# A change to a kernel

A Trainium2 kernel in Tile. Each change is traced through the code before it is run; then its result is given, and at the end why.

## The inputs

From the reference program:

~~~python
kernel_name = 'mk_flamingo_gated_d1_seqx_r4_957b65'
~~~

The reference program's inputs, by name, type and shape:

~~~text
x: float32 [4, 512, 512]
ctx_2048: float32 [4, 1601, 512]
g_xattn: float32 [1]
g_ffn: float32 [1]
L0_xattn_q_w: float32 [512, 512]
L0_xattn_q_b: float32 [512]
L0_xattn_k_w: float32 [512, 512]
L0_xattn_k_b: float32 [512]
L0_xattn_v_w: float32 [512, 512]
L0_xattn_v_b: float32 [512]
L0_xattn_k_img_w: float32 [512, 512]
L0_xattn_k_img_b: float32 [512]
L0_xattn_v_img_w: float32 [512, 512]
L0_xattn_v_img_b: float32 [512]
L0_xattn_o_w: float32 [512, 512]
L0_xattn_o_b: float32 [512]
L0_xattn_norm_q_w: float32 [512]
L0_xattn_norm_k_w: float32 [512]
L0_xattn_norm_k_img_w: float32 [512]
L0_ffn_w_gate: float32 [512, 8]
L0_ffn_w_gate_up: float32 [8, 512, 512]
L0_ffn_w_down: float32 [8, 256, 512]
L0_ffn_w_sh_gate_up: float32 [512, 2048]
L0_ffn_w_sh_down: float32 [1024, 512]
~~~

## The kernel

This version passes the check below. Parts that the changes do not touch are left out, as marked.

~~~python
import math
from contextlib import ExitStack
import concourse.bass as bass
import concourse.tile as tile
from concourse import mybir
from concourse.masks import make_identity
from concourse._compat import with_exitstack
F32 = mybir.dt.float32
FPR = mybir.dt.float32r
BF16 = mybir.dt.bfloat16
I32 = mybir.dt.int32
AF = mybir.ActivationFunctionType
ALU = mybir.AluOpType
AX = mybir.AxisListType
PSUM = bass.MemoryType.PSUM
DRAM = bass.MemoryType.DRAM
P = 128
B, L, D = 4, 512, 512
T = B * L
NH, HD = 16, 32
NTXT, NIMG = 1344, 257
NK = NTXT + NIMG
NCC = D // P
NG = 4
# ... lines 25 to 40 stand in the diff
def flamingo_block(ctx: ExitStack, tc: tile.TileContext, a: dict, out: bass.AP, dbg=None):
    nc = tc.nc
    const = ctx.enter_context(tc.tile_pool(name="const", bufs=1))
    dram = ctx.enter_context(tc.tile_pool(name="dram", bufs=1, space=DRAM))
    idf = const.tile([P, P], F32, name="idf")
    make_identity(nc, idf)
    idr = const.tile([P, P], FPR, name="idr")
# ... lines 48 to 57 stand in the diff
        return t
    def split_weight(pool, stage, ap, name, tag=None, cols=D):
        n = ap.shape[1]
        h = pool.tile([P, n, cols], FPR, name=name + "h", tag=(tag or name) + "h")
        l = pool.tile([P, n, cols], FPR, name=name + "l", tag=(tag or name) + "l")
        for c in range(n):
            raw = stage.tile([P, cols], F32, name=f"{name}raw{c}", tag="wraw")
            nc.sync.dma_start(raw, ap[:, c, :])
# ... lines 66 to 122 stand in the diff
        l = wp.tile([P, NCC, P], FPR, name=f"cl{name}", tag="cl")
        nc.sync.dma_start(raw[:, :, :m], ap)
        nc.gpsimd.tensor_scalar(h[:, :, :m], raw[:, :, :m], 1.0, 0.0, ALU.mult, ALU.add)
        nc.vector.tensor_sub(l[:, :, :m], raw[:, :, :m], bc(h[:, :, :m]))
        return h, l
    def layernorm(wp, dst, src, name):
        st = wp.tile([P, 6], F32, name=f"bs{name}", tag="bs")
        mv = wp.tile([P, 2], F32, name=f"mv{name}", tag="mv")
        nc.vector.bn_stats(st, src)
# ... lines 132 to 348 stand in the diff
    NF = FS // P
    Xn = dram.tile([T, D], F32, name="Xn")
    Acc = dram.tile([T, D], F32, name="Acc")
    Xs = dram.tile([NB * P, D], F32, name="Xs")
    Ys = dram.tile([NB * P, D], F32, name="Ys")
    rt = ctx.enter_context(tc.tile_pool(name="rt", bufs=1))
    logits = rt.tile([P, NT, NE], F32, name="logits")
    def tanh_gate(ap, name):
        g = rt.tile([P, 1], F32, name=name)
        nc.gpsimd.dma_start(g, ap.partition_broadcast(P))
        nc.scalar.activation(g, g, AF.Tanh)
        return g
    gx = tanh_gate(a["gx"], "gx")
    gf = tanh_gate(a["gf"], "gf")
    with ExitStack() as s:
        w2 = s.enter_context(tc.tile_pool(name="w2", bufs=1))
        wp = s.enter_context(tc.tile_pool(name="wp2", bufs=2))
        stg = s.enter_context(tc.tile_pool(name="stg2", bufs=2))
        cp = s.enter_context(tc.tile_pool(name="cp", bufs=1))
        cp2 = s.enter_context(tc.tile_pool(name="cp2", bufs=2))
        psp = s.enter_context(tc.tile_pool(name="ps2", bufs=8, space=PSUM))
        zero = w2.tile([P, D], F32, name="zero")
        nc.gpsimd.memset(zero, 0.0)
        for i in range(NB):
            nc.gpsimd.dma_start(Xs[i * P:(i + 1) * P, :], zero)
        Wo = split_weight(w2, stg, a["wo"], "wo")
        Wg = split_weight(w2, stg, a["wg"], "wg", cols=NE)
        Wgu = (w2.tile([P, NCC, 2 * FS], FPR, name="wguh"), w2.tile([P, NCC, 2 * FS], FPR, name="wgul"))
        for j in range(4):
            for c in range(NCC):
                raw = stg.tile([P, D], F32, name=f"wgur{j}_{c}", tag="wraw")
                f = slice(j * D, (j + 1) * D)
                nc.sync.dma_start(raw, a["wsgu"][:, c, f])
                nc.gpsimd.tensor_scalar(Wgu[0][:, c, f], raw, 1.0, 0.0, ALU.mult, ALU.add)
                nc.vector.tensor_sub(Wgu[1][:, c, f], raw, bc(Wgu[0][:, c, f]))
        Wd = split_weight(w2, stg, a["wsd"], "wsd")
        bo = bcast_row(w2, a["bo"], "bo")
        for ch in range(NT // CH):
            xh = cp2.tile([P, NCC, CH * P], FPR, name=f"xh{ch}", tag="xh")
            xl = cp2.tile([P, NCC, CH * P], FPR, name=f"xl{ch}", tag="xl")
            x2 = []
            for k in range(CH):
                t = ch * CH + k
                b, q0 = t // 4, (t % 4) * P
                h, l = load_split(wp, Ad[b].rearrange("(c p) q -> p c q", p=P)[:, :, q0:q0 + P], P, f"o{t}")
                po = psp.tile([P, D], F32, name=f"po{t}", tag="ps")
                mm3(po, h, l, Wo[0], Wo[1], P)
                xt = wp.tile([P, D], F32, name=f"x2i{t}", tag="x2i")
                nc.sync.dma_start(xt, a["x"][t * P:(t + 1) * P, :])
                ob = wp.tile([P, D], F32, name=f"ob{t}", tag="ob")
                nc.vector.tensor_add(ob, po, bo)
                xr = cp2.tile([P, D], F32, name=f"x2{t}", tag=f"x2_{k}")
                nc.vector.scalar_tensor_tensor(xr, ob, gx, xt, ALU.mult, ALU.add)
                x2.append(xr)
                xn = wp.tile([P, D], F32, name=f"xn2{t}", tag="xn2")
                layernorm(wp, xn, xr, f"m{t}")
                nc.sync.dma_start(Xn[t * P:(t + 1) * P, :], xn)
                pt = psp.tile([P, NCC, P], F32, name=f"mt{t}", tag="ps")
                for c in range(NCC):
                    nc.tensor.transpose(pt[:, c, :], xn[:, c * P:(c + 1) * P], idf)
                f = slice(k * P, (k + 1) * P)
                nc.scalar.copy(xh[:, :, f], pt)
                nc.vector.tensor_sub(xl[:, :, f], pt, bc(xh[:, :, f]))
            pl = psp.tile([NE, CH * P], F32, name=f"pl{ch}", tag="ps")
            for c in range(NCC):
                nc.tensor.matmul(pl, Wg[0][:, c, :], xh[:, c, :], start=(c == 0), stop=False)
                nc.tensor.matmul(pl, Wg[1][:, c, :], xh[:, c, :], start=False, stop=False)
                nc.tensor.matmul(pl, Wg[0][:, c, :], xl[:, c, :], start=False, stop=(c == NCC - 1))
            ls = wp.tile([NE, CH * P], F32, name=f"ls{ch}", tag="ls")
            nc.vector.tensor_copy(ls, pl)
            pl2 = psp.tile([P, CH, NE], F32, name=f"plt{ch}", tag="ps")
            for k in range(CH):
                nc.tensor.transpose(pl2[:, k, :], ls[:, k * P:(k + 1) * P], idf[:NE, :NE])
            nc.vector.tensor_copy(logits[:, ch * CH:(ch + 1) * CH, :], pl2)
            ah = cp.tile([P, NF, CH * P], FPR, name=f"ah{ch}", tag="ah")
            al = cp.tile([P, NF, CH * P], FPR, name=f"al{ch}", tag="al")
            for j in range(NF):
                pp2 = []
                for u in range(2):
                    pg = psp.tile([P, CH * P], F32, name=f"pg{ch}_{j}_{u}", tag="ps")
                    f = slice(u * FS + j * P, u * FS + (j + 1) * P)
                    for c in range(NCC):
                        nc.tensor.matmul(pg, Wgu[0][:, c, f], xh[:, c, :], start=(c == 0), stop=False)
                        nc.tensor.matmul(pg, Wgu[1][:, c, f], xh[:, c, :], start=False, stop=False)
                        nc.tensor.matmul(pg, Wgu[0][:, c, f], xl[:, c, :], start=False, stop=(c == NCC - 1))
                    pp2.append(pg)
                sg = wp.tile([P, CH * P], F32, name=f"sg{ch}_{j}", tag="sg")
                nc.scalar.activation(sg, pp2[0], AF.Silu)
                ac = wp.tile([P, CH * P], F32, name=f"ac{ch}_{j}", tag="ac")
                nc.vector.tensor_mul(ac, sg, pp2[1])
                nc.gpsimd.tensor_scalar(ah[:, j, :], ac, 1.0, 0.0, ALU.mult, ALU.add)
                nc.vector.tensor_sub(al[:, j, :], ac, bc(ah[:, j, :]))
            for k in range(CH):
                t = ch * CH + k
                py = psp.tile([P, D], F32, name=f"py{t}", tag="ps")
                mm3(py, ah[:, :, k * P:(k + 1) * P], al[:, :, k * P:(k + 1) * P], Wd[0], Wd[1], P, n=NF)
                acc = wp.tile([P, D], F32, name=f"acc{t}", tag="acc")
                nc.vector.scalar_tensor_tensor(acc, py, gf, x2[k], ALU.mult, ALU.add)
                nc.sync.dma_start(Acc[t * P:(t + 1) * P, :], acc)
    with ExitStack() as s:
        w3 = s.enter_context(tc.tile_pool(name="w3", bufs=1))
        rp = s.enter_context(tc.tile_pool(name="rp", bufs=1))
        bp = s.enter_context(tc.tile_pool(name="bp", bufs=3))
        psp = s.enter_context(tc.tile_pool(name="ps3", bufs=2, space=PSUM))
        We = w3.tile([P, NE, 6, D], F32, name="we")
        for e in range(NE):
            nc.sync.dma_start(We[:, e, 0:NCC, :], a["wgu"][e])
            nc.sync.dma_start(We[:, e, NCC:, :], a["wd"][e])
# ... lines 457 to 463 left out
        nc.vector.tensor_sub(ex, top, top[:, :, 0:1].broadcast_to(shp))
        nc.scalar.activation(ex, ex, AF.Exp)
        z = rp.tile([P, NT], F32, name="z")
        nc.vector.tensor_reduce(z, ex, AX.X, ALU.add)
        nc.vector.reciprocal(z, z)
        nc.vector.tensor_mul(ex, ex, z.unsqueeze(2).broadcast_to(shp))
# ... lines 470 to 472 left out
        nc.vector.tensor_scalar(z2, z2, gf, None, ALU.mult)
        wt = rp.tile([P, NT, 2], F32, name="wt")
        nc.vector.tensor_mul(wt, ex[:, :, 0:2], z2.unsqueeze(2).broadcast_to([P, NT, 2]))
        lane = rp.tile([P, NE], F32, name="lane")
        nc.gpsimd.iota(lane, pattern=[[1, NE]], base=0, channel_multiplier=0, allow_small_or_imprecise_dtypes=True)
# ... lines 478 to 480 left out
        lane_b = lane.unsqueeze(1).broadcast_to(shp)
        for k in range(2):
            nc.vector.tensor_tensor(hot[k], lane_b, idxf[:, :, k:k + 1].broadcast_to(shp), ALU.is_equal)
        mask = rp.tile(shp, F32, name="mask")
        nc.vector.tensor_add(mask, hot[0], hot[1])
        ones = rp.tile([P, P], F32, name="ones")
        nc.gpsimd.memset(ones, 1.0)
        before = rp.tile([P, P], F32, name="before")
        nc.gpsimd.affine_select(before, ones, pattern=[[1, P]], compare_op=ALU.is_gt, fill=0.0, base=0, channel_multiplier=-1)
        pr = psp.tile([P, NT, NE], F32, name="pr", tag="px")
        nc.tensor.matmul(pr, before, mask, start=True, stop=True)
        pn = psp.tile([P, NT, NE], F32, name="pn", tag="px")
        nc.tensor.matmul(pn, ones, mask, start=True, stop=True)
# ... lines 494 to 526 left out
        for t in range(NT):
            xn = bp.tile([P, D], F32, name=f"xs{t}", tag="xs")
# ... lines 529 to 532 left out
        for i in range(NB):
            xb = bp.tile([P, D], F32, name=f"xb{i}", tag="xb")
            nc.sync.dma_start(xb, Xs[i * P:(i + 1) * P, :])
            pt = psp.tile([P, NCC, P], F32, name=f"bt{i}", tag="pt")
            for c in range(NCC):
                nc.tensor.transpose(pt[:, c, :], xb[:, c * P:(c + 1) * P], idf)
            xt = bp.tile([P, NCC, P], F32, name=f"xbt{i}", tag="xbt")
# ... lines 540 to 549 left out
            pa = psp.tile([P, 2, P], F32, name=f"bat{i}", tag="pt")
            for c in range(2):
                nc.tensor.transpose(pa[:, c, :], ac[:, c * P:(c + 1) * P], idf)
            at = bp.tile([P, 2, P], F32, name=f"bact{i}", tag="bact")
# ... lines 554 to 560 left out
        for t in range(NT):
            acc = bp.tile([P, D], F32, name=f"fa{t}", tag="fa")
            nc.sync.dma_start(acc, Acc[t * P:(t + 1) * P, :])
            for k in range(2):
# ... lines 565 to 569 left out
                acc = r
            nc.sync.dma_start(out[t * P:(t + 1) * P, :], acc)
_W = dict(wq="q_w", wk="k_w", wv="v_w", wki="k_img_w", wvi="v_img_w", wo="o_w")
_V = dict(bq="q_b", bk="k_b", bv="v_b", bki="k_img_b", bvi="v_img_b", bo="o_b",
          nq="norm_q_w", nk="norm_k_w", nki="norm_k_img_w")
# ... lines 575 to 585 left out
    a["ctx_txt"] = tiles(ctx[:, NIMG:].reshape(B * NTXT, D))
    a["ctx_img"] = tiles(ctx[:, :2 * P].reshape(B * 2 * P, D))
# ... lines 588 to 615 left out
~~~

## The check

Each version is built for the chip and then run in the instruction-level simulator with its race detector on. The run must end, and the outputs must be finite and agree with the reference within bounds. A version can fail by a data race, a semaphore race, a deadlock, NaN or inf, wrong values, a read of memory that it has not written, or a refusal by the build. The simulator fills memory that was never written with NaN and refuses most reads of bytes that still belong to an earlier tile. Tile gives a tile its slot at its first write; tiles of one tag take their slots in the order in which the code first writes them, while other ready work may be reordered; a deadlock over slots is found when the kernel is built. The race detector takes semaphore waits and drains, with what follows from them, as order. Queue order serves between TensorE's matmuls and transposes, except in the row-tile case below; on another engine it does not order a compute instruction's write after an earlier compute instruction's read, whatever the distance. It also counts as data races, when nothing orders them, two engines on one PSUM bank and 32-partition quadrant, reads included; two matmuls from different row tiles of one tiling mode into one bank and quadrant; and two Pool instructions in which different Q7 cores both read or both write the same 16 partitions, the cores being counted from each operand's start partition. A wait on an engine's compute instruction covers its earlier compute instructions. Most reads of SBUF or PSUM bytes last written under another tensor's name are refused, padding included.

## Change 1, to the kernel above

~~~diff
--- before.py
+++ after.py
@@ -25,16 +25,18 @@
 NE, FI, FS = 8, 256, 1024
 QEPS, LEPS = 1e-6, 1e-5
 HALF = 336
+LAST = [11, 21, 32, 42]
+NP = [2] * 16
+P_BUFS = 12
 KT = [(i * P, min(P, NK - i * P)) for i in range((NK + P - 1) // P)]
 def bc(ap):
     return ap.bitcast(F32)
 def merge(*streams):
-    live = [[iter(g), n, 0] for g, n in streams if n > 0]
+    live = [[iter(g), n, 0.0, lo, hi] for g, n, lo, hi in streams if n > 0]
     while live:
-        s = min(live, key=lambda e: (e[2] + 1) / e[1])
+        s = min(live, key=lambda e: e[3] + (e[4] - e[3]) * e[2] / e[1])
         try:
-            next(s[0])
-            s[2] += 1
+            s[2] += next(s[0])
         except StopIteration:
             live.remove(s)
 @with_exitstack
@@ -48,10 +50,427 @@
     nc.vector.tensor_copy(idr, idf)
     mhalf = const.tile([P, 1], F32, name="mhalf")
     nc.gpsimd.memset(mhalf, -0.5)
+    ones = const.tile([P, HD], F32, name="ones")
+    nc.gpsimd.memset(ones, 1.0)
     Kd = [dram.tile([2, D, NK], F32, name=f"Kd{b}") for b in range(B)]
     Vd = [dram.tile([NK, D], F32, name=f"Vd{b}") for b in range(B)]
     Qd = [dram.tile([2, D, L], F32, name=f"Qd{b}") for b in range(B)]
     Ad = [dram.tile([D, L], F32, name=f"Ad{b}") for b in range(B)]
+    def split(h, l, src, heng=None, leng=None):
+        nc.gpsimd.tensor_scalar(h, src, 1.0, 0.0, ALU.mult, ALU.add)
+        (leng or nc.vector).tensor_sub(l, src, bc(h))
+    def mm3(ps, xh, xl, w, m, n=NCC, step=3):
+        for c in range(n):
+            wh, wl = w[c]
+            nc.tensor.matmul(ps, xh[:, c, :m], wh, start=(c == 0), stop=False)
+            nc.tensor.matmul(ps, xh[:, c, :m], wl, start=False, stop=False)
+            nc.tensor.matmul(ps, xl[:, c, :m], wh, start=False, stop=(c == n - 1))
+            yield 648.0
+    def run(g):
+        for _ in g:
+            pass
+    with ExitStack() as s:
+        sb = s.enter_context(tc.tile_pool(name="sb", bufs=1))
+        ps = s.enter_context(tc.tile_pool(name="ps", bufs=1, space=PSUM))
+        BUFS = dict(cr=2, ch=2, cl=2, kf=2, kn=2, kh=2, kl=2, vf=2, sq=1, p=P_BUFS, qst=2, vg=2, cs=1, jk=2,
+                    st=2, s=3, av=1, m=2, at=2, fin=3, x=2)
+        def tl(pool, shape, dt, name, tag):
+            return pool.tile(shape, dt, name=name, tag=tag, bufs=BUFS.get(tag, 2))
+        def row(dst, ap):
+            nc.gpsimd.dma_start(dst, ap.partition_broadcast(P))
+        def load_weight(ap, name, place):
+            w = []
+            for c in range(NCC):
+                raw = tl(sb, [P, D], F32, f"{name}r{c}", "cr")
+                nc.sync.dma_start(raw, ap[:, c, :])
+                h, l = place(c)
+                split(h, l, raw)
+                w.append((h, l))
+            return w
+        NKS = 8
+        vec = sb.tile([P, 3, D], F32, name="vec", tag="vec")
+        bk, bv, nk = (vec[:, i, :] for i in range(3))
+        def in_slots(name, tags):
+            ts = [tl(sb, [P, 4, D], FPR, f"{name}{i}", t) for i, t in enumerate(tags)]
+            return lambda c: (ts[0][:, c, :], ts[1][:, c, :])
+        kslot = {}
+        def in_kst(base):
+            def place(c):
+                r = []
+                for j in range(2):
+                    n = base + 2 * c + j
+                    if n // 3 not in kslot:
+                        kslot[n // 3] = tl(sb, [P, 3, D], FPR, f"wi{n // 3}", f"K{n // 3}")
+                    r.append(kslot[n // 3][:, n % 3, :])
+                return r
+            return place
+        def in_p(name):
+            def place(c):
+                return [tl(sb, [P, D], FPR, f"{name}{c}_{j}", "p") for j in range(2)]
+            return place
+        for t in [f"K{i}" for i in range(NKS)] + ["W0", "W1", "W2", "W3", "vec", "veca", "vecq"]:
+            BUFS[t] = 1
+        def kv_load(ap, m, name):
+            raw = tl(sb, [P, NCC, P], F32, f"cr{name}", "cr")
+            h = tl(sb, [P, NCC, P], FPR, f"ch{name}", "ch")
+            l = tl(sb, [P, NCC, P], FPR, f"cl{name}", "cl")
+            nc.sync.dma_start(raw[:, :, :m], ap)
+            split(h[:, :, :m], l[:, :, :m], raw[:, :, :m])
+            return h, l
+        def proj_norm(xhl, m, W, bias, name, ptag):
+            pk = tl(ps, [P, D], F32, f"pk{name}", ptag)
+            yield from mm3(pk[:m], *xhl, W, m)
+            kf = tl(sb, [P, D], F32, f"kf{name}", "kf")
+            nc.vector.tensor_add(kf[:m], pk[:m], bias[:m])
+            yield 50.0
+            sq = tl(sb, [P, D], BF16, f"sq{name}", "sq")
+            ss = tl(sb, [P, 3], F32, f"ss{name}", "ss")
+            nc.scalar.activation(sq[:m], kf[:m], AF.Square, accum_out=ss[:m, 0:1])
+            yield 50.0
+            nc.gpsimd.tensor_scalar(ss[:m, 1:2], ss[:m, 0:1], 1.0 / D, QEPS, ALU.mult, ALU.add)
+            nc.gpsimd.tensor_tensor(ss[:m, 2:3], ss[:m, 1:2], mhalf[:m], ALU.pow)
+            return kf, ss
+        def norm_store(kf, ss, m, wnorm, dests, name, ptag):
+            kn = tl(sb, [P, D], F32, f"kn{name}", "kn")
+            nc.vector.scalar_tensor_tensor(kn[:m], kf[:m], ss[:m, 2:3], wnorm[:m], ALU.mult, ALU.mult)
+            yield 50.0
+            pt = tl(ps, [P, NCC, P], F32, f"pt{name}", ptag)
+            for c in range(NCC):
+                nc.tensor.transpose(pt[:, c, :m], kn[:m, c * P:(c + 1) * P], idf[:m, :m])
+            kh = tl(sb, [P, NCC, P], FPR, f"kh{name}", "kh")
+            kl = tl(sb, [P, NCC, P], FPR, f"kl{name}", "kl")
+            nc.scalar.copy(kh[:, :, :m], pt[:, :, :m])
+            yield 430.0
+            nc.vector.tensor_sub(kl[:, :, :m], pt[:, :, :m], bc(kh[:, :, :m]))
+            for dst, d0, s0, n in dests:
+                for i, src in ((0, kh), (1, kl)):
+                    nc.sync.dma_start(
+                        dst[i].rearrange("(c p) k -> p c k", p=P)[:, :, d0:d0 + n],
+                        bc(src[:, :, s0:s0 + n]))
+            yield 50.0
+        def v_project(xhl, m, W, bias, dests, name, ptag):
+            pv = tl(ps, [P, D], F32, f"pv{name}", ptag)
+            yield from mm3(pv[:m], *xhl, W, m)
+            vf = tl(sb, [P, D], F32, f"vf{name}", "vf")
+            nc.vector.tensor_add(vf[:m], pv[:m], bias[:m])
+            for dst, d0, s0, n in dests:
+                nc.sync.dma_start(dst[d0:d0 + n, :], vf[s0:s0 + n, :])
+            yield 50.0
+        def layernorm(dst, src, name):
+            st = tl(sb, [P, 6], F32, f"bs{name}", "bs")
+            mv = tl(sb, [P, 4], F32, f"mv{name}", "mv")
+            nc.vector.bn_stats(st, src)
+            nc.vector.bn_aggr(mv[:, 0:2], st)
+            yield 50.0
+            nc.gpsimd.tensor_scalar(mv[:, 2:3], mv[:, 1:2], 1.0, LEPS, ALU.mult, ALU.add)
+            nc.gpsimd.tensor_tensor(mv[:, 3:4], mv[:, 2:3], mhalf, ALU.pow)
+            yield 50.0
+            nc.vector.tensor_scalar(dst, src, mv[:, 0:1], mv[:, 3:4], ALU.subtract, ALU.mult)
+        class KV:
+            def __init__(self, ap, m, name, wk_, wv_, vecs, dk, dv, tags=("m", "m", "m")):
+                self.__dict__.update(ap=ap, m=m, name=name, wk=wk_, wv=wv_, vecs=vecs, dk=dk, dv=dv, tags=tags)
+            def prepare(self):
+                self.x = kv_load(self.ap, self.m, self.name)
+                yield 0.0
+            def multiply(self):
+                self.kf = yield from proj_norm(self.x, self.m, self.wk, self.vecs[0], "k" + self.name, self.tags[0])
+                yield from v_project(self.x, self.m, self.wv, self.vecs[1], self.dv, "v" + self.name, self.tags[1])
+            def finish(self):
+                yield from norm_store(*self.kf, self.m, self.vecs[2], self.dk, "k" + self.name, self.tags[2])
+        class Q:
+            def __init__(self, t, w, vecs, tags):
+                self.__dict__.update(t=t, w=w, vecs=vecs, tags=tags)
+            def prepare(self):
+                t = self.t
+                xt = tl(sb, [P, D], F32, f"x{t}", "x")
+                nc.sync.dma_start(xt, a["x"][t * P:(t + 1) * P, :])
+                xn = tl(sb, [P, D], F32, f"xn{t}", "at")
+                yield from layernorm(xn, xt, f"q{t}")
+                yield 50.0
+                pt = tl(ps, [P, NCC, P], F32, f"xt{t}", self.tags[3])
+                for c in range(NCC):
+                    nc.tensor.transpose(pt[:, c, :], xn[:, c * P:(c + 1) * P], idf)
+                h = tl(sb, [P, NCC, P], FPR, f"qh{t}", "ch")
+                l = tl(sb, [P, NCC, P], FPR, f"ql{t}", "cl")
+                nc.scalar.copy(h, pt)
+                yield 430.0
+                nc.vector.tensor_sub(l, pt, bc(h))
+                self.x = (h, l)
+            def multiply(self):
+                self.kf = yield from proj_norm(self.x, P, self.w, self.vecs[0], f"q{self.t}", self.tags[0])
+            def finish(self):
+                dq = [(Qd[self.t // 4], (self.t % 4) * P, 0, P)]
+                yield from norm_store(*self.kf, P, self.vecs[1], dq, f"q{self.t}", self.tags[2])
+        def txt_job(t, tags=("m", "m", "m")):
+            k0, k1 = t * P, (t + 1) * P
+            dk, dv = [], []
+            for b in range(B):
+                lo, hi = max(k0, b * NTXT), min(k1, (b + 1) * NTXT)
+                if lo < hi:
+                    dk.append((Kd[b], lo - b * NTXT, lo - k0, hi - lo))
+                    dv.append((Vd[b], lo - b * NTXT, lo - k0, hi - lo))
+            return KV(a["ctx_txt"][t], P, f"t{t}", Wk, Wv, (bk, bv, nk), dk, dv, tags)
+        Wki = load_weight(a["wki"], "wki", in_kst(0))
+        veca = tl(sb, [P, 3, D], F32, "veca", "veca")
+        for i, n in enumerate(("bki", "bvi", "nki")):
+            row(veca[:, i, :], a[n])
+        Wvi = load_weight(a["wvi"], "wvi", in_kst(8))
+        Wq = load_weight(a["wq"], "wq", in_p("wq"))
+        vecq = tl(sb, [P, 2, D], F32, "vecq", "vecq")
+        row(vecq[:, 0, :], a["bq"])
+        row(vecq[:, 1, :], a["nq"])
+        nc.vector.tensor_scalar(vecq[:, 1, :], vecq[:, 1, :], 1.0 / math.sqrt(HD), None, ALU.mult)
+        Wk = load_weight(a["wk"], "wk", in_slots("wk", ("W0", "W1")))
+        Wv = load_weight(a["wv"], "wv", in_slots("wv", ("W2", "W3")))
+        for i, n in enumerate(("bk", "bv", "nk")):
+            row(vec[:, i, :], a[n])
+        tags = ("s", "st", "m", "av")
+        kvs = []
+        for t in range(9):
+            if t < 8:
+                m, ap = P, a["ctx_img"][t]
+                dk = [(Kd[t // 2], NTXT + (t % 2) * P, 0, P)]
+                dv = [(Vd[t // 2], NTXT + (t % 2) * P, 0, P)]
+            else:
+                m, ap = B, a["ctx_odd"]
+                dk = [(Kd[b], NK - 1, b, 1) for b in range(B)]
+                dv = [(Vd[b], NK - 1, b, 1) for b in range(B)]
+            kvs.append(KV(ap, m, f"i{t}", Wki, Wvi, [veca[:, i, :] for i in range(3)], dk, dv, tags))
+        kvs += [txt_job(t, tags) for t in range(LAST[0])]
+        qs = [Q(t, Wq, [vecq[:, i, :] for i in range(2)], tags) for t in range(T // P)]
+        jobs = []
+        while kvs or qs:
+            if kvs:
+                jobs.append(kvs.pop(0))
+            if qs:
+                jobs.append(qs.pop(0))
+        n = len(jobs)
+        run(jobs[0].prepare())
+        for i in range(n + 1):
+            st = []
+            if i < n:
+                st.append((jobs[i].multiply(), 5300.0 if isinstance(jobs[i], KV) else 2700.0, 0.0, 1.0))
+            if i >= 1:
+                st.append((jobs[i - 1].finish(), 530.0, 0.7, 1.0))
+            if i + 1 < n:
+                st.append((jobs[i + 1].prepare(), 600.0, 0.0, 0.6))
+            merge(*st)
+        Kst = [tl(sb, [100, NK + 1], FPR, f"Kst{i}", f"K{i}") for i in range(NKS)]
+        one = [tl(sb, [2, NK], F32, f"one{i}", "vg") for i in range(2)]
+        for i, (lo, hi) in enumerate(((0, NTXT), (NTXT, NK))):
+            nc.gpsimd.memset(one[i], 0.0)
+            nc.gpsimd.memset(one[i][:, lo:hi], 1.0)
+        for k in Kst:
+            nc.vector.tensor_scalar(k[:, NK:], idf[:100, 0:1], 0.0, None, ALU.mult)
+            for i in range(2):
+                nc.sync.dma_start(bc(k[96 + 2 * i:98 + 2 * i, :NK]), one[i])
+        groups = {}
+        def load_group(i):
+            b, g = divmod(i, NG)
+            q = tl(sb, [100, NG, L], FPR, f"qst{i}", "qst")
+            for r, hl in ((0, 0), (1, 0), (2, 1)):
+                nc.sync.dma_start(
+                    bc(q[32 * r:32 * r + 32]),
+                    Qd[b][hl, g * P:(g + 1) * P, :].rearrange("(h d) q -> d h q", d=HD))
+            ks = []
+            for h in range(NG):
+                k = Kst[(i * NG + h) % NKS]
+                r0 = g * P + h * HD
+                for r, hl in ((0, 0), (1, 1), (2, 0)):
+                    nc.sync.dma_start(bc(k[32 * r:32 * r + 32, :NK]), Kd[b][hl, r0:r0 + HD, :])
+                ks.append(k)
+            v = tl(sb, [P, len(KT), P], F32, f"vg{i}", "vg")
+            nf = NK // P
+            nc.sync.dma_start(v[:, :nf, :], Vd[b][:nf * P, g * P:(g + 1) * P].rearrange("(t p) d -> p t d", p=P))
+            nc.sync.dma_start(v[:NK - nf * P, nf, :], Vd[b][nf * P:, g * P:(g + 1) * P])
+            groups[i] = (q, ks, v)
+        CHK = [(0, 448), (448, 448), (896, 448), (NTXT, NIMG)]
+        def scores(i):
+            q, ks, v = groups[i]
+            ne = NG - NP[i]
+            nm = tl(sb, [P, NG, 4, 3], F32, f"nm{i}", "nm")
+            mx = tl(sb, [P, NG, 4, 2], F32, f"mx{i}", "mx")
+            dd = tl(sb, [P, NG, 4, 3], F32, f"dd{i}", "dd")
+            ds = tl(sb, [P, NG, 4, 2], F32, f"ds{i}", "ds")
+            cc = tl(sb, [P, 4, NG, 2, 2], FPR, f"cc{i}", "cc")
+            pend = []
+            def shift(h0, h1):
+                if h0 >= h1:
+                    return
+                hs = slice(h0, h1)
+                nc.vector.tensor_reduce(mx[:, hs, :, 0], nm[:, hs], AX.X, ALU.min)
+                src = mx
+                if h1 <= ne:
+                    t = tl(sb, [P, NG, 4, 3], F32, f"tt{i}_{h0}", "tt")
+                    nc.vector.tensor_sub(t[:, hs], mx[:, hs, :, 0:1].broadcast_to([P, h1 - h0, 4, 3]), nm[:, hs])
+                    yield 100.0
+                    nc.scalar.activation(t[:, hs], t[:, hs], AF.Exp)
+                    yield 100.0
+                    nc.vector.tensor_mul(t[:, hs], t[:, hs], dd[:, hs])
+                    nc.vector.tensor_reduce(ds[:, hs, :, 0], t[:, hs], AX.X, ALU.add)
+                    yield 100.0
+                    nc.scalar.activation(ds[:, hs], ds[:, hs], AF.Ln)
+                    yield 100.0
+                    nc.vector.tensor_sub(ds[:, hs], mx[:, hs], ds[:, hs])
+                    src = ds
+                d4 = src[:, hs].rearrange("p h t k -> p t h k")
+                nc.vector.tensor_copy(cc[:, :, hs, :, 0], d4)
+                nc.vector.tensor_sub(cc[:, :, hs, :, 1], d4, bc(cc[:, :, hs, :, 0]))
+            for h in range(NG):
+                for t in range(4):
+                    lhsT = q[0:96, h, t * P:(t + 1) * P]
+                    for c, (k0, n) in enumerate(CHK):
+                        pt = tl(ps, [P, 512], F32, f"s{i}_{h}_{t}_{c}", "s")
+                        w = n + (n & 1)
+                        nc.tensor.matmul(pt[:, :w], lhsT, ks[h][0:96, k0:k0 + w], start=True, stop=True)
+                        m_out = nm[:, h, t, c:c + 1] if c < 3 else mx[:, h, t, 1:2]
+                        nc.vector.tensor_reduce(m_out, pt[:, :n], AX.X, ALU.max, negate=True)
+                        while pend:
+                            pend.pop()()
+                        if h < ne:
+                            def f(pt=pt, n=n, m_out=m_out, d_out=dd[:, h, t, c:c + 1] if c < 3 else ds[:, h, t, 1:2],
+                                  nm_=f"j{i}_{h}_{t}_{c}"):
+                                jk = tl(sb, [P, 448], BF16, nm_, "jk")
+                                nc.scalar.activation(jk[:, :n], pt[:, :n], AF.Exp, bias=m_out, accum_out=d_out)
+                            pend.append(f)
+                        yield w / 2.37
+                if h == ne - 1:
+                    while pend:
+                        pend.pop()()
+                    yield 50.0
+                    yield from shift(0, ne)
+            yield 50.0
+            yield from shift(ne, NG)
+            yield 200.0
+            pc = tl(ps, [16, L], FPR, f"pc{i}", "m")
+            for t in range(4):
+                nc.tensor.transpose(pc[:, t * P:(t + 1) * P], cc[:, t].rearrange("p h k s -> p (h k s)"), idr)
+            cs = tl(sb, [16, L], FPR, f"cs{i}", "cs")
+            nc.vector.tensor_copy(cs, bc(pc))
+            for h in range(NG):
+                nc.sync.dma_start(bc(q[96:100, h, :]), bc(cs[4 * h:4 * h + 4, :]))
+            yield 230.0
+        NF_ = NTXT // P
+        ORDER = list(range(NF_ + 1, len(KT))) + [NF_] + list(range(NF_))
+        MID = NTXT - NF_ * P
+        def attend(i):
+            b, g = divmod(i, NG)
+            q, ks, v = groups.pop(i)
+            ne = NG - NP[i]
+            pheads = range(ne, NG)
+            av = tl(ps, [P, L], F32, f"av{i}", "av")
+            acc_i, acc_t = {}, {}
+            yi = tl(sb, [P, L], F32, f"yi{i}", "fin") if ne < NG else None
+            state = dict(started=set())
+            def mm(h, kt, p, r0, r1, stop):
+                k = (h, "t" if (h >= ne and r0 < MID and kt == NF_) or kt < NF_ else "i") if h >= ne else (h, "")
+                nc.tensor.matmul(av[HD * h:HD * h + HD], v[r0:r1, kt, HD * h:HD * h + HD], p[r0:r1],
+                                 start=k not in state["started"], stop=stop)
+                state["started"].add(k)
+            def weigh(kt, kw, pt):
+                for h in range(NG):
+                    if h < ne:
+                        mm(h, kt, pt[h], 0, kw, kt == ORDER[-1])
+                    elif kt == NF_:
+                        mm(h, kt, pt[h], MID, P, True)
+                        state["mid"] = pt
+                    else:
+                        if kt == 0:
+                            mm(h, NF_, state["mid"][h], 0, MID, False)
+                        mm(h, kt, pt[h], 0, kw, kt == ORDER[-1])
+                for h in pheads:
+                    if kt == ORDER[0]:
+                        acc_i[h] = pt[h]
+                    elif kt > NF_:
+                        nc.gpsimd.tensor_add(acc_i[h][:kw], acc_i[h][:kw], pt[h][:kw])
+                    elif kt == NF_:
+                        nc.gpsimd.tensor_add(acc_i[h][MID:], acc_i[h][MID:], pt[h][MID:])
+                    elif kt == 0:
+                        acc_t[h] = pt[h]
+                        nc.gpsimd.tensor_add(acc_t[h][:MID], acc_t[h][:MID], state["mid"][h][:MID])
+                    else:
+                        nc.gpsimd.tensor_add(acc_t[h], acc_t[h], pt[h])
+                if kt == NF_ and ne < NG:
+                    nc.vector.tensor_copy(yi[HD * ne:], av[HD * ne:])
+            prev = None
+            exps = []
+            for kt in ORDER:
+                k0, kw = KT[kt]
+                pt = []
+                for h in range(NG):
+                    st = tl(ps, [P, L], F32, f"st{i}_{kt}_{h}", "st")
+                    nc.tensor.matmul(st[:kw], ks[h][0:100, k0:k0 + kw], q[0:100, h, :], start=True, stop=True)
+                    p = tl(sb, [P, L], F32, f"p{i}_{kt}_{h}", "p")
+                    while exps:
+                        exps.pop()()
+                    exps.append(lambda p=p, st=st, kw=kw: nc.scalar.activation(p[:kw], st[:kw], AF.Exp))
+                    pt.append(p)
+                    yield 216.0
+                if prev:
+                    weigh(*prev)
+                    yield 940.0
+                prev = (kt, kw, pt)
+            exps.pop()()
+            yield 100.0
+            weigh(*prev)
+            at = tl(sb, [P, L], F32, f"at{i}", "at")
+            nc.vector.tensor_copy(at, av)
+            yield 940.0
+            post.append(finish(i, at, yi, acc_i, acc_t, ne))
+        def finish(i, at, yi, acc_i, acc_t, ne):
+            b, g = divmod(i, NG)
+            if ne < NG:
+                r0 = HD * ne
+                z = [tl(ps, [P, L], F32, f"z{i}_{k}", "m") for k in range(2)]
+                for h in range(ne, NG):
+                    for k, acc in enumerate((acc_t, acc_i)):
+                        nc.tensor.matmul(z[k][HD * h:HD * h + HD], ones, acc[h], start=True, stop=True)
+                yield 940.0
+                rs = []
+                for k in range(2):
+                    r = tl(sb, [P, L], F32, f"rz{i}_{k}", "fin")
+                    nc.scalar.activation(r[r0:], z[k][r0:], AF.Ln)
+                    rs.append(r)
+                for r in rs:
+                    nc.scalar.activation(r[r0:], r[r0:], AF.Exp, scale=-1.0)
+                yield 300.0
+                nc.vector.tensor_mul(at[r0:], at[r0:], rs[0][r0:])
+                nc.vector.tensor_mul(yi[r0:], yi[r0:], rs[1][r0:])
+                nc.vector.tensor_add(at[r0:], at[r0:], yi[r0:])
+            nc.sync.dma_start(Ad[b][g * P:(g + 1) * P, :], at)
+            yield 50.0
+        def chain(*gs):
+            for g in gs:
+                yield from g
+        def jobs_stream(js):
+            for j in js:
+                yield from j.prepare()
+                yield from j.multiply()
+                yield from j.finish()
+        post = []
+        load_group(0)
+        run(scores(0))
+        n = B * NG
+        for i in range(n):
+            ATT = 13 * (4 * 216 + 940) + 100.0
+            streams = [(attend(i), ATT, 0.0, 1.0)]
+            if i + 1 < n:
+                load_group(i + 1)
+                streams.append((scores(i + 1), 16 * (3 * 189 + 109) + 1000.0, 0.08, 0.9))
+            if post:
+                streams.append((post.pop(), 1290.0, 0.02, 0.25))
+            b, g = divmod(i, NG)
+            if b + 1 < B:
+                lo, hi = LAST[b], LAST[b + 1]
+                cuts = [lo + (hi - lo) * j // NG for j in range(NG + 1)]
+                js = [txt_job(t) for t in range(cuts[g], cuts[g + 1])]
+                if js:
+                    streams.append((jobs_stream(js), 5950.0 * len(js), 0.0, 0.92 if g == NG - 1 else 1.0))
+            merge(*streams)
+        run(post.pop())
+    if dbg is not None:
+        for b in range(B):
+            nc.sync.dma_start(dbg[b], Ad[b])
     def bcast_row(pool, ap, name, tag=None):
         t = pool.tile([P, ap.shape[-1]], F32, name=name, tag=tag or name)
         nc.gpsimd.dma_start(t, ap.partition_broadcast(P))
@@ -66,57 +485,12 @@
             nc.gpsimd.tensor_scalar(h[:, c, :], raw, 1.0, 0.0, ALU.mult, ALU.add)
             nc.vector.tensor_sub(l[:, c, :], raw, bc(h[:, c, :]))
         return h, l
-    def mm3(ps, xh, xl, wh, wl, m, n=NCC):
-        for c in range(n):
-            nc.tensor.matmul(ps, xh[:, c, :m], wh[:, c, :], start=(c == 0), stop=False)
-            nc.tensor.matmul(ps, xh[:, c, :m], wl[:, c, :], start=False, stop=False)
-            nc.tensor.matmul(ps, xl[:, c, :m], wh[:, c, :], start=False, stop=(c == n - 1))
     def rsqrt_small(pool, v, scale, eps, name):
         t = pool.tile([P, 1], F32, name=name + "t", tag="rs_t")
         r = pool.tile([P, 1], F32, name=name, tag="rs_r")
         nc.gpsimd.tensor_scalar(t, v, scale, eps, ALU.mult, ALU.add)
         nc.gpsimd.tensor_tensor(r, t, mhalf, ALU.pow)
         return r
-    def norm_project(wp, psp, trp, xh, xl, m, W, bias, wnorm, dests, name):
-        pk = psp.tile([P, D], F32, name=f"pk{name}", tag="proj")
-        mm3(pk[:m], xh, xl, W[0], W[1], m)
-        yield
-        kf = wp.tile([P, D], F32, name=f"kf{name}", tag="kf")
-        nc.vector.tensor_add(kf[:m], pk[:m], bias[:m])
-        sq = wp.tile([P, D], BF16, name=f"sq{name}", tag="sq")
-        ss = wp.tile([P, 1], F32, name=f"ss{name}", tag="ss")
-        nc.scalar.activation(sq[:m], kf[:m], AF.Square, accum_out=ss[:m])
-        r = rsqrt_small(wp, ss[:m], 1.0 / D, QEPS, f"r{name}") if m == P else None
-        if r is None:
-            t = wp.tile([P, 1], F32, name=f"rt{name}", tag="rs_t")
-            r = wp.tile([P, 1], F32, name=f"r{name}", tag="rs_r")
-            nc.gpsimd.tensor_scalar(t[:m], ss[:m], 1.0 / D, QEPS, ALU.mult, ALU.add)
-            nc.gpsimd.tensor_tensor(r[:m], t[:m], mhalf[:m], ALU.pow)
-        kn = wp.tile([P, D], F32, name=f"kn{name}", tag="kn")
-        nc.vector.scalar_tensor_tensor(kn[:m], kf[:m], r[:m], wnorm[:m], ALU.mult, ALU.mult)
-        yield
-        pt = trp.tile([P, NCC, P], F32, name=f"pt{name}", tag="proj")
-        for c in range(NCC):
-            nc.tensor.transpose(pt[:, c, :m], kn[:m, c * P:(c + 1) * P], idf[:m, :m])
-        kh = wp.tile([P, NCC, P], FPR, name=f"kh{name}", tag="kh")
-        kl = wp.tile([P, NCC, P], FPR, name=f"kl{name}", tag="kl")
-        nc.scalar.copy(kh[:, :, :m], pt[:, :, :m])
-        nc.vector.tensor_sub(kl[:, :, :m], pt[:, :, :m], bc(kh[:, :, :m]))
-        for dst, d0, s0, n in dests:
-            for i, src in ((0, kh), (1, kl)):
-                nc.sync.dma_start(
-                    dst[i].rearrange("(c p) k -> p c k", p=P)[:, :, d0:d0 + n],
-                    bc(src[:, :, s0:s0 + n]),
-                )
-        yield
-    def v_project(wp, psp, xh, xl, m, W, bias, dests, name):
-        pv = psp.tile([P, D], F32, name=f"pv{name}", tag="proj")
-        mm3(pv[:m], xh, xl, W[0], W[1], m)
-        vf = wp.tile([P, D], F32, name=f"vf{name}", tag="vf")
-        nc.vector.tensor_add(vf[:m], pv[:m], bias[:m])
-        for dst, d0, s0, n in dests:
-            nc.sync.dma_start(dst[d0:d0 + n, :], vf[s0:s0 + n, :])
-        yield
     def load_split(wp, ap, m, name):
         raw = wp.tile([P, NCC, P], F32, name=f"cr{name}", tag="cr")
         h = wp.tile([P, NCC, P], FPR, name=f"ch{name}", tag="ch")
@@ -132,217 +506,11 @@
         nc.vector.bn_aggr(mv, st)
         r = rsqrt_small(wp, mv[:, 1:2], 1.0, LEPS, f"lr{name}")
         nc.vector.tensor_scalar(dst, src, mv[:, 0:1], r, ALU.subtract, ALU.mult)
-    def transpose_split(wp, psp, src, name, hdst=None, ldst=None):
-        pt = psp.tile([P, NCC, P], F32, name=f"xt{name}", tag="proj")
-        for c in range(NCC):
-            nc.tensor.transpose(pt[:, c, :], src[:, c * P:(c + 1) * P], idf)
-        if hdst is None:
-            hdst = wp.tile([P, NCC, P], FPR, name=f"xh{name}", tag="xh")
-            ldst = wp.tile([P, NCC, P], FPR, name=f"xl{name}", tag="xl")
-        nc.scalar.copy(hdst, pt)
-        nc.vector.tensor_sub(ldst, pt, bc(hdst))
-        return hdst, ldst
-    with ExitStack() as s:
-        w0 = s.enter_context(tc.tile_pool(name="w0", bufs=1))
-        stg = s.enter_context(tc.tile_pool(name="stg", bufs=3))
-        wp = s.enter_context(tc.tile_pool(name="wp0", bufs=3))
-        psp = s.enter_context(tc.tile_pool(name="ps0", bufs=5, space=PSUM))
-        trp = s.enter_context(tc.tile_pool(name="ps0t", bufs=3, space=PSUM))
-        Wki = split_weight(w0, stg, a["wki"], "wki")
-        Wvi = split_weight(w0, stg, a["wvi"], "wvi")
-        Wq = split_weight(w0, stg, a["wq"], "wq")
-        bki = bcast_row(w0, a["bki"], "bki")
-        bvi = bcast_row(w0, a["bvi"], "bvi")
-        nki = bcast_row(w0, a["nki"], "nki")
-        bq = bcast_row(w0, a["bq"], "bq")
-        nq0 = bcast_row(w0, a["nq"], "nq0")
-        nq = w0.tile([P, D], F32, name="nq")
-        nc.vector.tensor_scalar(nq, nq0, 1.0 / math.sqrt(HD), None, ALU.mult)
-        for t in range(9):
-            if t < 8:
-                m, ap = P, a["ctx_img"][t]
-                dk = [(Kd[t // 2], NTXT + (t % 2) * P, 0, P)]
-                dv = [(Vd[t // 2], NTXT + (t % 2) * P, 0, P)]
-            else:
-                m, ap = B, a["ctx_odd"]
-                dk = [(Kd[b], NK - 1, b, 1) for b in range(B)]
-                dv = [(Vd[b], NK - 1, b, 1) for b in range(B)]
-            h, l = load_split(wp, ap, m, f"i{t}")
-            for _ in norm_project(wp, psp, trp, h, l, m, Wki, bki, nki, dk, f"ik{t}"):
-                pass
-            for _ in v_project(wp, psp, h, l, m, Wvi, bvi, dv, f"iv{t}"):
-                pass
-        for t in range(T // P):
-            xt = wp.tile([P, D], F32, name=f"x{t}", tag="x")
-            nc.sync.dma_start(xt, a["x"][t * P:(t + 1) * P, :])
-            xn = wp.tile([P, D], F32, name=f"xn{t}", tag="xn")
-            layernorm(wp, xn, xt, f"q{t}")
-            h, l = transpose_split(wp, trp, xn, f"q{t}")
-            dq = [(Qd[t // 4], (t % 4) * P, 0, P)]
-            for _ in norm_project(wp, psp, trp, h, l, P, Wq, bq, nq, dq, f"q{t}"):
-                pass
-    with ExitStack() as s:
-        kp = s.enter_context(tc.tile_pool(name="kp", bufs=1))
-        NKS = 9
-        Kst = [kp.tile([100, NK + 1], FPR, name=f"Kst{i}") for i in range(NKS)]
-        with tc.tile_pool(name="onep", bufs=1) as onep:
-            one = onep.tile([2, 2, NK], F32, name="one")
-            nc.vector.memset(one, 0.0)
-            nc.vector.memset(one[:, 0, :NTXT], 1.0)
-            nc.vector.memset(one[:, 1, NTXT:], 1.0)
-            for k in Kst:
-                nc.vector.tensor_scalar(k[:, NK:], idf[:100, 0:1], 0.0, None, ALU.mult)
-                nc.sync.dma_start(bc(k[96:98, :NK]), one[:, 0, :])
-                nc.sync.dma_start(bc(k[98:100, :NK]), one[:, 1, :])
-        w1 = s.enter_context(tc.tile_pool(name="w1", bufs=1))
-        stg = s.enter_context(tc.tile_pool(name="stg1", bufs=2))
-        wp = s.enter_context(tc.tile_pool(name="wp1", bufs=2))
-        gp = s.enter_context(tc.tile_pool(name="gp", bufs=2))
-        pp = s.enter_context(tc.tile_pool(name="pp", bufs=9))
-        sp = s.enter_context(tc.tile_pool(name="sp", bufs=2))
-        ps_s = s.enter_context(tc.tile_pool(name="ps_s", bufs=2, space=PSUM))
-        ps_t = s.enter_context(tc.tile_pool(name="ps_t", bufs=2, space=PSUM))
-        ps_a = s.enter_context(tc.tile_pool(name="ps_a", bufs=1, space=PSUM))
-        ps_m = s.enter_context(tc.tile_pool(name="ps_m", bufs=1, space=PSUM))
-        Wk = split_weight(w1, stg, a["wk"], "wk")
-        Wv = split_weight(w1, stg, a["wv"], "wv")
-        bk = bcast_row(w1, a["bk"], "bk")
-        bv = bcast_row(w1, a["bv"], "bv")
-        nk = bcast_row(w1, a["nk"], "nk")
-        def txt_tiles(t0, t1):
-            for t in range(t0, t1):
-                h, l = load_split(wp, a["ctx_txt"][t], P, f"t{t}")
-                k0, k1 = t * P, (t + 1) * P
-                dk, dv = [], []
-                for b in range(B):
-                    lo, hi = max(k0, b * NTXT), min(k1, (b + 1) * NTXT)
-                    if lo < hi:
-                        dk.append((Kd[b], lo - b * NTXT, lo - k0, hi - lo))
-                        dv.append((Vd[b], lo - b * NTXT, lo - k0, hi - lo))
-                yield from norm_project(wp, ps_m, ps_m, h, l, P, Wk, bk, nk, dk, f"k{t}")
-                yield from v_project(wp, ps_m, h, l, P, Wv, bv, dv, f"v{t}")
-        groups = {}
-        def load_group(i):
-            b, g = divmod(i, NG)
-            q = gp.tile([100, NG, L], FPR, name=f"qst{i}", tag="qst")
-            for r, hl in ((0, 0), (1, 0), (2, 1)):
-                nc.sync.dma_start(
-                    bc(q[32 * r:32 * r + 32]),
-                    Qd[b][hl, g * P:(g + 1) * P, :].rearrange("(h d) q -> d h q", d=HD),
-                )
-            ks = []
-            for h in range(NG):
-                k = Kst[(i * NG + h) % NKS]
-                r0 = g * P + h * HD
-                for r, hl in ((0, 0), (1, 1), (2, 0)):
-                    nc.sync.dma_start(bc(k[32 * r:32 * r + 32, :NK]), Kd[b][hl, r0:r0 + HD, :])
-                ks.append(k)
-            v = gp.tile([P, len(KT), P], F32, name=f"vg{i}", tag="vg")
-            nf = NK // P
-            nc.sync.dma_start(
-                v[:, :nf, :],
-                Vd[b][:nf * P, g * P:(g + 1) * P].rearrange("(t p) d -> p t d", p=P),
-            )
-            nc.sync.dma_start(v[:NK - nf * P, nf, :], Vd[b][nf * P:, g * P:(g + 1) * P])
-            groups[i] = (q, ks, v)
-        def scores(i):
-            q, ks, v = groups[i]
-            nm = sp.tile([P, NG, 4, 3], F32, name=f"nm{i}", tag="nm")
-            mx = sp.tile([P, NG, 4, 2], F32, name=f"mx{i}", tag="mx")
-            dd = sp.tile([P, NG, 4, 3], F32, name=f"dd{i}", tag="dd")
-            ds = sp.tile([P, NG, 4, 2], F32, name=f"ds{i}", tag="ds")
-            for h in range(NG):
-                for t in range(4):
-                    lhsT = q[0:96, h, t * P:(t + 1) * P]
-                    for c in range(3):
-                        ps = ps_s.tile([P, 2, 512], F32, name=f"s{i}_{h}_{t}_{c}", tag="s")
-                        jk = sp.tile([P, 2, HALF], BF16, name=f"j{i}_{h}_{t}_{c}", tag="jk")
-                        if c < 2:
-                            for j in range(2):
-                                k0 = (2 * c + j) * HALF
-                                nc.tensor.matmul(ps[:, j, :HALF], lhsT, ks[h][0:96, k0:k0 + HALF],
-                                                 start=True, stop=True)
-                            src, junk = ps[:, :, :HALF], jk
-                            m_out, d_out = nm[:, h, t, c:c + 1], dd[:, h, t, c:c + 1]
-                            axis = AX.XY
-                        else:
-                            nc.tensor.matmul(ps[:, 0, :NIMG + 1], lhsT, ks[h][0:96, NTXT:NK + 1],
-                                             start=True, stop=True)
-                            src, junk = ps[:, 0, :NIMG], jk[:, 0, :NIMG]
-                            m_out, d_out = mx[:, h, t, 1:2], ds[:, h, t, 1:2]
-                            axis = AX.X
-                        nc.vector.tensor_reduce(m_out, src, axis, ALU.max, negate=True)
-                        nc.scalar.activation(junk, src, AF.Exp, bias=m_out, accum_out=d_out)
-                    yield
-            tt = sp.tile([P, NG, 4, 2], F32, name=f"tt{i}", tag="tt")
-            nc.vector.tensor_tensor(mx[:, :, :, 0], nm[:, :, :, 0], nm[:, :, :, 1], ALU.min)
-            nc.vector.tensor_sub(tt, mx[:, :, :, 0:1].broadcast_to([P, NG, 4, 2]), nm[:, :, :, 0:2])
-            nc.scalar.activation(tt, tt, AF.Exp)
-            nc.vector.tensor_mul(tt, tt, dd[:, :, :, 0:2])
-            nc.vector.tensor_add(ds[:, :, :, 0], tt[:, :, :, 0], tt[:, :, :, 1])
-            nc.scalar.activation(ds, ds, AF.Ln)
-            nc.vector.tensor_sub(ds, mx, ds)
-            cc = sp.tile([P, 4, NG, 2, 2], FPR, name=f"cc{i}", tag="cc")
-            dst = ds.rearrange("p h t k -> p t h k")
-            nc.vector.tensor_copy(cc[:, :, :, :, 0], dst)
-            nc.vector.tensor_sub(cc[:, :, :, :, 1], dst, bc(cc[:, :, :, :, 0]))
-            pc = ps_m.tile([16, L], FPR, name=f"pc{i}", tag="proj")
-            for t in range(4):
-                nc.tensor.transpose(pc[:, t * P:(t + 1) * P],
-                                    cc[:, t].rearrange("p h k s -> p (h k s)"), idr)
-            cs = sp.tile([16, L], FPR, name=f"cs{i}", tag="cs")
-            nc.vector.tensor_copy(cs, bc(pc))
-            for h in range(NG):
-                nc.scalar.dma_start(bc(q[96:100, h, :]), bc(cs[4 * h:4 * h + 4, :]))
-            yield
-        def attend(i):
-            b, g = divmod(i, NG)
-            q, ks, v = groups.pop(i)
-            av = ps_a.tile([P, L], F32, name=f"av{i}", tag="av")
-            pend = None
-            def weigh(kt, kw, ps):
-                for h in range(NG):
-                    nc.tensor.matmul(av[HD * h:HD * h + HD], v[:kw, kt, HD * h:HD * h + HD], ps[h][:kw],
-                                     start=(kt == 0), stop=(kt == len(KT) - 1))
-            for kt, (k0, kw) in enumerate(KT):
-                pt = []
-                for h in range(NG):
-                    st = ps_t.tile([P, L], F32, name=f"st{i}_{kt}_{h}", tag="st")
-                    nc.tensor.matmul(st[:kw], ks[h][0:100, k0:k0 + kw], q[0:100, h, :], start=True, stop=True)
-                    p = pp.tile([P, L], F32, name=f"p{i}_{kt}_{h}", tag="p")
-                    nc.scalar.activation(p[:kw], st[:kw], AF.Exp)
-                    pt.append(p)
-                    yield
-                if pend:
-                    weigh(*pend)
-                pend = (kt, kw, pt)
-            weigh(*pend)
-            at = gp.tile([P, L], F32, name=f"at{i}", tag="at")
-            nc.vector.tensor_copy(at, av)
-            nc.sync.dma_start(Ad[b][g * P:(g + 1) * P, :], at)
-            yield
-        last = [11, 21, 32, 42]
-        for _ in txt_tiles(0, last[0]):
-            pass
-        load_group(0)
-        for _ in scores(0):
-            pass
-        n = B * NG
-        for i in range(n):
-            streams = [(attend(i), 53)]
-            if i + 1 < n:
-                load_group(i + 1)
-                streams.append((scores(i + 1), 17))
-            b, g = divmod(i, NG)
-            if b + 1 < B:
-                lo, hi = last[b], last[b + 1]
-                cuts = [lo + (hi - lo) * j // (NG - 1) for j in range(NG)] + [hi]
-                if g < NG - 1:
-                    streams.append((txt_tiles(cuts[g], cuts[g + 1]), 4 * (cuts[g + 1] - cuts[g])))
-            merge(*streams)
-    if dbg is not None:
-        for b in range(B):
-            nc.sync.dma_start(dbg[b], Ad[b])
+    def mm3(ps, xh, xl, wh, wl, m, n=NCC):
+        for c in range(n):
+            nc.tensor.matmul(ps, xh[:, c, :m], wh[:, c, :], start=(c == 0), stop=False)
+            nc.tensor.matmul(ps, xh[:, c, :m], wl[:, c, :], start=False, stop=False)
+            nc.tensor.matmul(ps, xl[:, c, :m], wh[:, c, :], start=False, stop=(c == n - 1))
     NT = T // P
     NB = 2 * T // P + NE - 1
     CH = 2
~~~

### Trace

1. Hunks in order.
 - Constants: `LAST`, `NP = [2]*16`, `P_BUFS = 12`. `merge` now weights each stream by its yields inside a window `lo..hi`.
 - Const tile `ones` [128, 32].
 - A new attention phase with one SBUF pool `sb` and one PSUM pool `ps` (tags s, st, m, av). Weights sit in slots `K0..K5`, `W0..W3` and `p`.
 - Projection jobs `KV` and `Q` are pipelined by `prepare/multiply/finish`; `Kst` takes `K0..K7`.
 - `scores` uses four chunks; heads 2 and 3 skip the sum of exponentials.
 - `attend` visits tiles in `ORDER`, keeps accumulators in `p` slots, and copies `av` to `yi` midway. `finish` normalises.
 - The main loop spreads text jobs over four cuts instead of three.
 - The old phases are removed, and the old `mm3` is redefined after the new phase.

2. Do the PSUM banks fit? s=3, st=2, m=2, av=1 makes 8 banks of 2 KiB. `pt` [P,512] F32 and `pc` [16,512] each take one bank. Eight of eight fit, and the pool closes before `ps2` opens.

3. SBUF in bytes per partition.
 - Eight tags (cr, ch, cl, kf, kn, kh, kl, vf) of 2×2048: 32768; sq 1024; p 12×2048 = 24576; qst 16384; vg 2×6656 = 13312; cs 2048; jk 1792; at 4096; fin 6144; x 4096. Subtotal 106240.
 - K: 8×6408, padded to 32 bytes, 51456. W: 32768. vec, veca, vecq: 16384. Running total 206848.
 - nm, mx, dd, ds, tt, cc doubled: 2176. ss, bs, mv: 192. Const idf, idr, mhalf, ones: 1184. Total 210400.
 - The Trainium skill leaves about 208 KiB, 212992 bytes, per partition after the descriptor scratch. About 2.5 KiB remains.

4. Can the 12 `p` slots deadlock? KT has 13 tiles, so `NF_` = 10, `MID` = 64 and `ORDER` = [11, 12, 10, 0..9].
 - Tiles 11 and 12 take 8; weigh(11) frees heads 0 and 1, leaving 6. Tile 10 makes 10; weigh(12) frees 4. Tile 0 makes 10; weigh(10) frees 2, leaving 8. Tile 1 makes 12.
 - Weigh(0) frees the two mid tiles and heads 0 and 1 of tile 0: 8 again. Each later trip peaks at 12 and ends at 8. After weigh(9), four accumulators remain.
 - The next group needs them freed before its third tile. `finish` starts at 0.02×23552 = 471, after three attend steps, so its `z` matmuls precede that need. No instruction that frees a slot depends on the tile that waits for it.

5. `fin` has three slots: `yi`, then two `rz`. The next `yi` is emitted at 5336/23552 = 0.227, before the multiplications (0.241) that free slots. Those multiplications need `at`, `yi(i)` and `rz` only, so the wait resolves.

6. Do the two 64-row matmuls in one `av` quadrant race? `mm(h, kt, pt[h], MID, P, True)` uses rows 64..127, and later `mm(h, NF_, state["mid"][h], 0, MID, False)` uses rows 0..63, into the same bank and quadrant. Different row tiles of one tiling mode need more than queue order there. Between them stands `nc.vector.tensor_copy(yi[HD * ne:], av[HD * ne:])`: it reads what the first wrote, and the second overwrites what it reads. Two waits form the order through VectorE. The key is "t" for the second, so `start=True` clears only that head's quadrant.

7. Are the accumulators and sums whole? `acc_i` is tile 11, 128 rows written; `acc_t` is tile 0, likewise. Tile 12 adds 65 rows, tile 10 adds rows 64.. to image and ..63 to text. Each alias is read by its own matmul before being added to. `z` is written on rows 64..127, and `Ln` reads `z[k][r0:]`, r0 = 64. GpSimd operands are all in SBUF.

8. `scores`: chunk widths 448, 448, 448, 258; the last reads `NTXT..NK`, whose column 1601 is set to zero by `k[:, NK:]`. For heads 2 and 3 `src` stays `mx`, both of whose columns are written. `dd` and `ds` are read for heads 0 and 1 only.

9. Phase zero: job i multiplies, job i−1 finishes, job i+1 prepares. `x` and `kf` are set in an earlier merge, and two buffers cover each. The rebindings of `layernorm`, `mm3` and `ones` come after their new uses have run.

10. Who writes `Kd[b+1]` before `load_group` reads it?
 - Batch 0: `kvs += [txt_job(t, tags) for t in range(LAST[0])]` writes tiles 0..10, keys 0..1407, before `load_group(0)`. Covered.
 - Batch 1: lo, hi = 11, 21, and `cuts = [lo + (hi - lo) * j // NG for j in range(NG + 1)]` gives [11, 13, 16, 18, 21].
 - Trip i=0 traces tiles 11, 12; i=1 tiles 13..15; i=2 tiles 16, 17. Trip i=3 has g=3 and leaves tiles 18, 19, 20.

11. Trip i=3 in code order: `load_group(i + 1)` runs at once, as a plain call, before `js` is built and before `merge(*streams)`. It traces `nc.sync.dma_start(bc(k[32 * r:32 * r + 32, :NK]), Kd[b][hl, r0:r0 + HD, :])` with b=1, over all 1601 keys, and the reads of `Vd[1]`. Tiles 18..20 hold text keys 2304..2687, that is positions 960..1343 of batch 1. Their writes come only from `jobs_stream(js)` in the later merge.

12. Could dependency tracking repair it? Tile orders accesses by trace order, so the later store waits for the earlier read, not the reverse. The removed loop used `cuts` over `NG - 1` with `if g < NG - 1`, finishing every tile by g=2; that guard is gone. The window `0.92 if g == NG - 1` moves emission inside the merge only, still after `load_group`.

13. What is then read? `Kd[1]` and `Vd[1]` are DRAM tiles of their own with bufs=1, so positions 960..1343 were never written by anything: NaN. They enter `Kst[0..3]`; `scores(4)` is in the same merge and multiplies them in chunk (896, 448), so the exponentials and `Ad[1]` take NaN. The same happens at i=7 and i=11.

14. Weighing. Slots, banks, row-tile order and space close. The finding is a read traced before its writer, certain on every schedule since trace order fixes the dependency. No instruction is left unordered, so it is not a race. Since unwritten memory holds NaN in the simulator, the forecast is NaN on the way, from group 4's keys; a report naming the unwritten read itself is the near alternative.

Verdict before the run: it produces NaN or inf (chance of passing: 4 in 100).

### Result

The version produced NaN or inf.

~~~text
NonfiniteError: Kd1_72 has 12288 nan elements, 23.985009369144286%
~~~

## Trying a fix

Steps 10 to 13 found this fault. `Kd1` is `Kd[1]`; 12288 NaN elements are 32 head rows times the 384 keys 960..1343, and 23.985% is 384 of 1601. Every text tile must therefore be traced before `load_group(i + 1)` at g=3, for all batches.

~~~diff
--- before.py
+++ after.py
@@ -463,5 +463,5 @@
             if b + 1 < B:
                 lo, hi = LAST[b], LAST[b + 1]
-                cuts = [lo + (hi - lo) * j // NG for j in range(NG + 1)]
+                cuts = [lo + (hi - lo) * min(j, NG - 1) // (NG - 1) for j in range(NG + 1)]
                 js = [txt_job(t) for t in range(cuts[g], cuts[g + 1])]
                 if js:
~~~

The cuts become [11, 14, 17, 21, 21], [21, 24, 28, 32, 32] and [32, 35, 38, 42, 42]. Each last slice is empty, so `if js:` skips it, and both `Kd[b + 1]` and `Vd[b + 1]` are complete before their loads. No tile grows. A trip now holds up to four text jobs, which changes the interleaving over the two `m` banks; a slot deadlock there, or a late race that the NaN hid, is the remaining risk. A pass is likelier. Chance of passing: 79 in 100.

The patched version passed the check.

The run confirms that ending each batch's text tiles at g=2 removes the NaN and opens no deadlock or race in this check; the patched version was not run on a chip. It cures the fault. "Every text tile must therefore be traced" is too wide: only those of batch b + 1 must be. The patch gives up the fourth cut, so text jobs fill three trips per batch, and the 0.92 window falls idle. Trips 3 and 7 could instead take tiles of batch b + 2, which `load_group(i + 1)` does not read there.

## Why change 1 failed

The deciding rule is that Tile orders accesses to a tile as the code traces them: a read traced before its store takes the bytes as they were, and the store then waits for the read.

Before the change, cuts over `NG - 1` and the guard `if g < NG - 1` protected the load.

A chip would be harmed too: the load fetches whatever the DRAM held instead of the projected keys and values (not run).

The trace in hindsight. The forecast was right, and by the real cause. Steps 10 and 11 decided it.

Step 13 is false in "were never written by anything": tiles 18 to 20 are stored later in that same merge, only after the read in trace order. The run stopped at the NaN in `Kd[1]`, so the spread to `Ad[1]`, and the repeats at i=7 and i=11, were not observed.

The slot, bank, row-tile and space conclusions (steps 2 to 6) hold: the patched version keeps those lines and passes the same check. No second fault showed.

To carry over. When work that fills a DRAM tile is redistributed over loop trips, find the trip that first loads that tile and check that every producer of the bytes it reads is traced before that load call, including within the same trip.
